# A change to a kernel

A Trainium2 kernel in raw Bass. Each change is traced through the code before it is run; then its result is given, and at the end why.

## The inputs

From the reference program:

~~~python
kernel_name = 'mk_perceiver_d1_seqx_r4_3c84a5'
~~~

The reference program's inputs, by name, type and shape:

~~~text
x: float32 [1, 128, 256]
ctx_1024: float32 [1, 12544, 256]
L0_xattn_Wq: float32 [256, 256]
L0_xattn_bq: float32 [256]
L0_xattn_Wk: float32 [256, 256]
L0_xattn_bk: float32 [256]
L0_xattn_Wv: float32 [256, 256]
L0_xattn_bv: float32 [256]
L0_xattn_Wo: float32 [256, 256]
L0_xattn_bo: float32 [256]
L0_attn_wg_w: float32 [256, 256]
L0_attn_wg_b: float32 [256]
L0_attn_wq_w: float32 [256, 256]
L0_attn_wq_b: float32 [256]
L0_attn_wk_w: float32 [256, 256]
L0_attn_wk_b: float32 [256]
L0_attn_wv_w: float32 [256, 256]
L0_attn_wv_b: float32 [256]
L0_attn_out_w: float32 [256, 256]
L0_attn_out_b: float32 [256]
L0_ffn_attn_norm_w: float32 [256]
L0_ffn_ffn_norm_w: float32 [256]
L0_ffn_wq: float32 [256, 256]
L0_ffn_wk: float32 [256, 256]
L0_ffn_wv: float32 [256, 256]
L0_ffn_wo: float32 [256, 256]
L0_ffn_router_w: float32 [256, 8]
L0_ffn_w1: float32 [8, 256, 512]
L0_ffn_w3: float32 [8, 256, 512]
L0_ffn_w2: float32 [8, 512, 256]
L0_ffn_freqs_cis: float32 [512, 16]
~~~

## The kernel

This version passes the check below. Parts that the changes do not touch are left out, as marked.

~~~python
from contextlib import ExitStack
import concourse.bass as bass
from concourse import mybir
F32 = mybir.dt.float32
F32R = mybir.dt.float32r
I32 = mybir.dt.int32
ALU = mybir.AluOpType
ACT = mybir.ActivationFunctionType
AX_X = mybir.AxisListType.X
P = 128
D = 256
DC = D // P
H = 16
HD = D // H
VW = HD + 1
PAIRS = H // 2
KEYS = 12544
BLOCKS = 7
CHUNKS = KEYS // P // BLOCKS
STEPS = CHUNKS // 2
HALF = CHUNKS // 2
GROUPS = 4
GH = H // GROUPS
EXPERTS = 8
INNER = 512
IC = INNER // P
SCALE = 0.25
MASKED = -4.0e9
EPS_LN, EPS_RMS, EPS_Z = 1e-5, 1e-6, 1e-6
WEIGHTS = ["xq", "xk", "xv", "xo", "aq", "ak", "av", "ag", "ao", "fq", "fk", "fv", "fo"]
BIASES = ["bxq", "bxk", "bxv", "bxo", "baq", "bak", "bav", "bag", "bao", "anw", "fnw"]
C_ID, C_BM, C_CA, C_HM, C_MM, C_LT = 0, 128, 256, 384, 392, 408
C_N = C_LT + EXPERTS * EXPERTS
COUNTING = [
    "ch_ready",
    "cl_ready",
    "kv_done",
    "kvf_ready",
    "kh_ready",
    "kl_ready",
    "val_ready",
    "kt_done",
    "kt_ready",
    "mx_done",
    "mx_read",
    "curmax_ready",
    "mparts_ready",
    "mt_done",
    "qmat_ready",
    "qmat1_ready",
    "bmax_ready",
    "sc_done",
    "exp_ready",
    "pv_done",
    "part_ready",
]
ONCE = [
    "pool_setup", "dve_ident", "dve_pvzero", "act_wkvh", "dve_wkvl",
    "dve_xn", "pe_xnT", "dve_xnT", "pe_q", "dve_qparts", "pe_qT", "dve_qmat", "act_qmat",
    "dve_dmax", "act_bw", "pe_partT", "dve_partT_read",
    "dve_att", "pe_attT", "dve_attT", "pe_xo",
    "dve_a_xn", "pe_a_xnT", "dve_a_xnT", "pe_a_proj", "dve_a_neg", "dve_a_vg", "act_a_exp", "dve_a_qkv",
    "pe_a_qT", "pe_a_kv", "dve_a_kvr", "pe_a_num", "dve_a_out", "pe_a_outT", "dve_a_outT", "pe_a_o",
    "dve_c_xn", "pe_c_xnT", "dve_c_xnT", "pe_c_proj", "dve_c_qk", "pe_c_qkT", "dve_c_kbd",
    "pe_c_scores", "dve_c_sub", "act_c_exp", "pe_c_pT", "dve_c_pT", "act_c_pT", "pe_c_pv",
    "dve_c_oT", "pe_c_o", "dve_c_att", "pe_c_attT", "dve_c_attT", "pe_c_proj_o",
    "dve_m_t", "pe_m_tT", "dve_m_tT", "pe_m_logits", "dve_m_sub", "act_m_exp", "dve_m_w",
    "pe_m_h1", "pe_m_h3", "act_m_sig", "dve_m_g", "pe_m_gT", "act_m_gT", "pe_m_down", "pe_m_all",
    "dve_fin",
]
LOADS = ["ld_x", "ld_const", "ld_q", "ld_kv", "ld_ctx0", "ld_ctx1", "ld_small", "ld_experts0",
         "ld_experts1", "ld_experts2", "ld_experts3", "experts_loaded", "stored"]
def perceiver_layer(nc, dr, out):
    ctx = ExitStack()
    with ctx:
        def sb(name, shape, dt=F32):
            return ctx.enter_context(nc.sbuf_tensor(name, shape, dt))
        S = {n: ctx.enter_context(nc.semaphore(n)) for n in COUNTING + ONCE + LOADS + ["dve_chain"]}
        x = sb("x_in", [P, D])
        w = {n: sb("w_" + n, [P, DC, D]) for n in WEIGHTS}
        router = sb("router", [P, DC, EXPERTS])
        bias = sb("bias", [P, len(BIASES), D])
        const = sb("const", [P, C_N])
        freqs = sb("freqs", [P, HD])
        ident_r = sb("ident_r", [P, P], F32R)
        ones = sb("ones", [P, 1])
        parts = sb("parts", [P, BLOCKS + 1, GROUPS * P])
        bmax = sb("bmax", [P, BLOCKS, H])
        small = sb("small", [P, 512])
        xn = sb("xn", [P, D])
        xnT = sb("xnT", [P, DC, P])
        ARENA = 142 * 1024
        at = [(nc.sbuf_base + 31) // 32 * 32]
        arena_end = at[0] + ARENA
        sb("arena", [P, ARENA // 4])
        arena_start = at[0]
        def place(name, shape, dt=F32):
            size = 4
            for n in shape[1:]:
                size *= n
            h = nc.alloc_sbuf_tensor_at(name, shape, dt, offset=at[0])
            at[0] += (size + 31) // 32 * 32
            assert at[0] <= arena_end, (name, at[0] - arena_end)
            return h
        kT = place("kT", [P, STEPS, PAIRS, 2 * P], F32R)
        ctxT = place("ctxT", [P, CHUNKS, DC, P])
        kparts = [place(f"kparts{i}", [P, PAIRS, P], F32R) for i in range(2)]
        val = place("val", [P, CHUNKS, H, VW])
        cparts = [place(f"cparts{i}", [P, 2, DC, P], F32R) for i in range(2)]
        wkv = place("wkv", [P, 2, DC, 2 * D], F32R)
        kvf = [place(f"kvf{i}", [P, 2, D]) for i in range(2)]
        kbias = place("kbias", [P, 2, D])
        probs = [place(f"probs{i}", [P, GH, P]) for i in range(GROUPS)]
        qmat = place("qmat", [P, H, P], F32R)
        qparts = place("qparts", [P, H, 96], F32R)
        stepmax = place("stepmax", [P, STEPS, H])
        curmax = place("curmax", [P, H])
        maxparts = place("maxparts", [P, P], F32R)
        at[0] = arena_start
        w3 = place("w3", [P, EXPERTS, DC, INNER])
        w1 = place("w1", [P, EXPERTS, DC, INNER])
        w2 = place("w2", [P, EXPERTS, IC, D])
        ta = place("ta", [P, 2 * D])
        tb = place("tb", [P, 2 * D])
        tc = place("tc", [P, 2 * D])
        sm = place("sm", [P, H, P])
        pT = place("pT", [P, H, P])
        kbd = place("kbd", [P, DC, H // DC, P])
        oT = place("oT", [P, GROUPS, P])
        vaug = place("vaug", [P, H, VW])
        kvr = place("kvr", [P, DC, P + H // DC])
        x1, x2, xl, hres = (place(n, [P, D]) for n in ("x1", "x2", "xl", "hres"))
        fin = place("fin", [P, D])
        share = place("share", [P, EXPERTS, 1])
        B = [ctx.enter_context(nc.psum_tensor(f"bank{i}", [P, 512], F32)) for i in range(8)]
        kv_bank, kt_bank, mx_bank, sc_bank, pv_bank = B[0], B[1], B[2:4], B[4:7], B[7]
        ident = const[:, C_ID:C_ID + P]
        def kv_of(b, j):
            odd = j % 2 == 1 if isinstance(b, int) and b == 0 else j % CHUNKS == 1
            return sc_bank[2] if odd else kv_bank
        def bv(first, n=1):
            i = BIASES.index(first)
            return bias[:, i:i + n, :]
        def per_head(v, n):
            return v.unsqueeze(2).broadcast_to([v.shape[0], v.shape[1], n])
        def over_heads(v, n):
            return v.unsqueeze(1).broadcast_to([v.shape[0], n, v.shape[1]])
        block = ctx.enter_context(nc.Block())
        @block.sync
        def _(sp):
            def ctx_load(b, half):
                if not isinstance(b, int) or b > 0:
                    sp.wait_ge(S["cl_ready"], b * CHUNKS - CHUNKS + HALF * (half + 1))
                sp.dma_start(ctxT[:, HALF * half:HALF * (half + 1), :, :],
                             dr["ctxT"][b, half]).then_inc(S[f"ld_ctx{half}"], 16)
            def weight(name):
                return w[name][:, :, :], dr["w_" + name].rearrange("(c p) n -> p c n", p=P)
            sp.dma_start(x[:, :], dr["x"]).then_inc(S["ld_x"], 16)
            sp.dma_start(*weight("xk")).then_inc(S["ld_kv"], 16)
            sp.dma_start(*weight("xv")).then_inc(S["ld_kv"], 16)
            sp.dma_start(const[:, :], dr["const"]).then_inc(S["ld_const"], 16)
            sp.dma_start(*weight("xq")).then_inc(S["ld_q"], 16)
            sp.dma_start(bias[:, :, :].rearrange("p n d -> p (n d)"), dr["biases"].partition_broadcast(P)
# ... lines 164 to 169 left out
            sp.dma_start(freqs[:, :], dr["freqs"][0:P, :]).then_inc(S["ld_small"], 16)
            with sp.Fori(1, BLOCKS, 1) as b:
                ctx_load(b, 0)
                ctx_load(b, 1)
            sp.wait_ge(S["pv_done"], BLOCKS * CHUNKS * GROUPS)
            sp.wait_ge(S["part_ready"], BLOCKS + 1)
            for e in range(0, EXPERTS, 2):
                for big, name in ((w1, "w1"), (w3, "w3")):
# ... lines 178 to 191 left out
        def _(pool):
# ... lines 193 to 200 left out
            def context_low(b, j):
                n = b * CHUNKS + j
                pool.wait_ge(S["ch_ready"], n + 1)
                pool.tensor_tensor(cparts[j % 2][:, 1, :, :], ctxT[:, j % CHUNKS, :, :],
                                   cparts[j % 2][:, 0, :, :].bitcast(F32), ALU.subtract
                                   ).then_inc(S["cl_ready"], 1)
            def low_parts(n, i):
                pool.wait_ge(S["kh_ready"], n + 1)
                pool.tensor_tensor(
                    kparts[i][:, :, 32:64],
                    kvf[i][:, 0, :].rearrange("p (a c) -> p a c", c=32),
                    kparts[i][:, :, 0:32].bitcast(F32), ALU.subtract).then_inc(S["kl_ready"], 1)
            def values(b, j):
                if not isinstance(b, int) or b > 0:
                    pool.wait_ge(S["pv_done"], b * (CHUNKS * GROUPS) - (CHUNKS - j - 1) * GROUPS)
                pool.tensor_tensor(
                    val[:, j, :, 0:HD],
                    kvf[j % 2][:, 1, :].rearrange("p (h d) -> p h d", d=HD),
                    bv("bxv")[:, 0, :].rearrange("p (h d) -> p h d", d=HD), ALU.add).then_inc(S["val_ready"], 1)
            def first_steps():
                for s in range(STEPS):
                    low_parts(2 * s + 1, 1)
                    values(0, 2 * s)
                    values(0, 2 * s + 1)
                    context_low(0, 2 * s + 4)
                    low_parts(2 * s + 2, 0)
                    if s < STEPS - 1:
                        context_low(0, 2 * s + 5)
            def steps(b, last):
                for s in range(STEPS):
                    if s > 0:
                        values(b, 2 * s - 1)
                    low_parts(b * CHUNKS + 2 * s + 1, 1)
                    if not (last and s == STEPS - 1):
                        context_low(b, 2 * s + 3)
                    values(b, 2 * s)
                    if not (last and s == STEPS - 1):
                        low_parts(b * CHUNKS + 2 * s + 2, 0)
                    if not (last and s >= STEPS - 2):
                        context_low(b, 2 * s + 4)
                values(b, CHUNKS - 1)
# ... lines 242 to 244 left out
            context_low(0, 2)
            context_low(0, 3)
            first_steps()
            with pool.Fori(1, BLOCKS - 1, 1) as b:
                steps(b, False)
            steps(BLOCKS - 1, True)
        @block.scalar
        def _(act):
            def context_high(b, j):
                n = b * CHUNKS + j
                act.wait_ge(S[f"ld_ctx{j % CHUNKS // HALF}"], (b + j // CHUNKS) * 16 + 16)
                if not isinstance(b, int) or n >= 2:
                    act.wait_ge(S["kv_done"], n - 1)
                act.activation(cparts[j % 2][:, 0, :, :], ctxT[:, j % CHUNKS, :, :], ACT.Copy
                               ).then_inc(S["ch_ready"], 1)
            act.wait_ge(S["ld_kv"], 32)
            for i, name in enumerate(("xk", "xv")):
                last = act.activation(wkv[:, 0, :, i * D:(i + 1) * D], w[name][:, :, :], ACT.Copy)
            last.then_inc(S["act_wkvh"], 1)
            context_high(0, 0)
            context_high(0, 1)
            act.wait_ge(S["pe_qT"], GROUPS)
            for g in (1, 3):
                act.activation(qmat[0:96, GH * g:GH * (g + 1), :],
                               B[2 + g][0:96, :].rearrange("p (h q) -> p h q", q=P), ACT.Copy
                               ).then_inc(S["act_qmat"], 1)
            def high_parts(n, i):
                act.wait_ge(S["kvf_ready"], n + 1)
                if not isinstance(n, int) or n >= 2:
                    act.wait_ge(S["kt_done"], 2 * n - 2)
                for seg in (0, 2):
                    last = act.activation(kparts[i][:, :, 32 * seg:32 * seg + 32],
                                          kvf[i][:, 0, :].rearrange("p (a c) -> p a c", c=32), ACT.Copy)
                last.then_inc(S["kh_ready"], 1)
            def keys_out(j, u):
                act.wait_ge(S["kt_done"], 2 * j + u + 1)
                act.activation(kT[:, j // 2, 4 * u:4 * u + 4, (j % 2) * P:(j % 2 + 1) * P],
                               kt_bank[:, :].rearrange("p (a k) -> p a k", k=P), ACT.Copy).then_inc(S["kt_ready"], 1)
            def max_rows(b):
                for h in range(GH, 2 * GH):
                    if h == GH:
                        act.wait_ge(S["mt_done"], b * 2 + 2)
                    last = act.activation(qmat[96:P, h, :], mx_bank[1][96:P, 0:P], ACT.Copy,
                                          scale=const[96:P, C_MM + h:C_MM + h + 1])
                last.then_inc(S["qmat1_ready"], 1)
            def part_out(c):
                act.activation(parts[:, c, :], pv_bank[:, :], ACT.Copy).then_inc(S["part_ready"], 1)
            def exponential(c, k):
                n = c * (CHUNKS * GROUPS) + k
                act.wait_ge(S["sc_done"], n + 1)
                if k >= GROUPS:
                    act.wait_ge(S["pv_done"], n - (GROUPS - 1))
                act.activation(probs[k % GROUPS][:, :, :],
                               sc_bank[k % 3][:, :].rearrange("p (h q) -> p h q", q=P), ACT.Exp
                               ).then_inc(S["exp_ready"], 1)
            def first_steps():
                for s in range(STEPS):
                    high_parts(2 * s + 1, 1)
                    context_high(0, 2 * s + 4)
                    keys_out(2 * s, 0)
                    keys_out(2 * s, 1)
                    high_parts(2 * s + 2, 0)
                    keys_out(2 * s + 1, 0)
                    if s < STEPS - 1:
                        context_high(0, 2 * s + 5)
                    keys_out(2 * s + 1, 1)
                max_rows(0)
            def steps(b, last):
                for s in range(STEPS):
                    k = 8 * s
                    exponential(b - 1, k)
                    if s == 0:
                        part_out(b - 1)
                    exponential(b - 1, k + 1)
                    if s > 0:
                        exponential(b - 1, k + 2)
                    high_parts(b * CHUNKS + 2 * s + 1, 1)
                    if s == 0:
                        exponential(b - 1, k + 2)
                    exponential(b - 1, k + 3)
                    if not (last and s == STEPS - 1):
                        context_high(b, 2 * s + 3)
                    for i in range(4, 7):
                        exponential(b - 1, k + i)
                    if not (last and s == STEPS - 1):
                        high_parts(b * CHUNKS + 2 * s + 2, 0)
                    exponential(b - 1, k + 7)
                    if not (last and s >= STEPS - 2):
                        context_high(b, 2 * s + 4)
                max_rows(b)
            act.wait_ge(S["pool_setup"], 1)
            high_parts(0, 0)
            context_high(0, 2)
            context_high(0, 3)
            first_steps()
            with act.Fori(1, BLOCKS - 1, 1) as b:
                steps(b, False)
            steps(BLOCKS - 1, True)
            for k in range(CHUNKS * GROUPS):
                exponential(BLOCKS - 1, k)
                if k == 0:
                    part_out(BLOCKS - 1)
                if k == 1:
                    act.wait_ge(S["dve_dmax"], 1)
                    act.activation(bmax[:, :, :], bmax[:, :, :], ACT.Exp).then_inc(S["act_bw"], 1)
            act.wait_ge(S["pv_done"], BLOCKS * CHUNKS * GROUPS)
            part_out(BLOCKS)
            act.wait_ge(S["dve_a_neg"], 1)
            act.activation(tc[:, :], tc[:, :], ACT.Exp).then_inc(S["act_a_exp"], 1)
            act.wait_ge(S["dve_a_vg"], 1)
            act.activation(tb[:, D:2 * D], tb[:, D:2 * D], ACT.Exp, scale=-1.0).then_inc(S["act_a_exp"], 1)
            for g in range(GROUPS):
                act.wait_ge(S["dve_c_sub"], g + 1)
                for h in range(GH * g, GH * (g + 1)):
                    last = act.activation(sm[:, h, :], sm[:, h, :], ACT.Exp, scale=SCALE,
                                          bias=small[:, 48 + h:49 + h])
                last.then_inc(S["act_c_exp"], 1)
            for g in (1, 3):
                act.wait_ge(S["pe_c_pT"], g + 1)
                act.activation(pT[:, GH * g:GH * (g + 1), :],
                               B[g][:, :].rearrange("p (h q) -> p h q", q=P), ACT.Copy).then_inc(S["act_c_pT"], 1)
            act.wait_ge(S["dve_m_sub"], 1)
            act.activation(small[:, 8:16], small[:, 8:16], ACT.Exp).then_inc(S["act_m_exp"], 1)
            def sigmoid(e, i):
                act.wait_ge(S["pe_m_h1"], e + 1)
                if not isinstance(e, int) or e >= 2:
                    act.wait_ge(S["dve_m_g"], e - 1)
                act.activation(sig[i], B[i][:, :], ACT.Sigmoid).then_inc(S["act_m_sig"], 1)
            def gated_out(e, i):
                act.wait_ge(S["pe_m_gT"], e + 1)
                if not isinstance(e, int) or e >= 2:
                    act.wait_ge(S["pe_m_down"], e - 1)
                act.activation(gT[i], B[4 + i][:, :], ACT.Copy).then_inc(S["act_m_gT"], 1)
            sig = [sm[:, 4 * i:4 * i + 4, :].rearrange("p a b -> p (a b)") for i in range(2)]
            gT = [pT[:, 4 * i:4 * i + 4, :].rearrange("p a b -> p (a b)") for i in range(2)]
            sigmoid(0, 0)
            sigmoid(1, 1)
            gated_out(0, 0)
            with act.Fori(1, EXPERTS // 2, 1) as m:
                for i in range(2):
                    sigmoid(m * 2 + i, i)
                    gated_out(m * 2 + (i - 1), 1 - i)
            gated_out(EXPERTS - 1, 1)
        @block.tensor
        def _(pe):
            def transpose_d(src, bank, done):
                for c in range(DC):
                    last = pe.transpose(bank[:, c * P:(c + 1) * P], src[:, c * P:(c + 1) * P], ident)
                last.then_inc(S[done], 1)
            def project(srcT, names, bank):
                for i, name in enumerate(names):
                    for c in range(DC):
                        last = pe.matmul(bank[:, i * D:(i + 1) * D], srcT[:, c, :], w[name][:, c, :],
                                         start=(c == 0), stop=(c == DC - 1))
                return last
            def keys_values(b, j, some=None):
                n = b * CHUNKS + j
                products = [(a, v, c) for a, v in ((0, 0), (1, 0), (0, 1)) for c in range(DC)]
                if some != 1:
                    pe.wait_ge(S["cl_ready"], n + 1)
                    if isinstance(b, int) and b == 0:
                        if j >= 2:
                            pe.wait_ge(S["kvf_ready"], n - 1)
                    elif j % CHUNKS == 2:
                        pe.wait_ge(S["kvf_ready"], n - 1)
                    elif j != 1 and j != CHUNKS + 1 and j > 0:
                        pe.wait_ge(S["kvf_ready"], n)
                bank = kv_of(b, j)
                for i, (a, v, c) in enumerate(products):
                    if some is None or i // (len(products) // 2) == some:
                        last = pe.matmul(bank[:, :], cparts[j % 2][:, a, c, :], wkv[:, v, c, :],
                                         start=(i == 0), stop=(i == len(products) - 1))
                if some != 0:
                    last.then_inc(S["kv_done"], 1)
            pe.wait_ge(S["ld_const"], 16)
            pe.wait_ge(S["dve_xn"], 1)
            transpose_d(xn, B[0], "pe_xnT")
            pe.wait_ge(S["dve_xnT"], 1)
            pe.wait_ge(S["ld_q"], 32)
            project(xnT, ["xq"], B[1]).then_inc(S["pe_q"], 1)
            pe.wait_ge(S["dve_wkvl"], 2)
            keys_values(0, 0)
            pe.wait_ge(S["dve_qparts"], 1)
            pe.wait_ge(S["dve_ident"], 1)
            pe.wait_ge(S["pool_setup"], 1)
            for g in range(GROUPS):
                for h in range(GH):
                    last = pe.transpose(B[2 + g][0:96, h * P:(h + 1) * P].bitcast(F32R), qparts[:, GH * g + h, :],
                                        ident_r[:, :])
                last.then_inc(S["pe_qT"], 1)
            def turn_keys(b, j, u):
                n = b * CHUNKS + j
                if u == 0:
                    pe.wait_ge(S["kl_ready"], n + 1)
                if u == 1 or not isinstance(b, int) or n > 0:
                    pe.wait_ge(S["kt_ready"], 2 * n + u)
                for p in range(PAIRS // 2):
                    last = pe.transpose(kt_bank[:, p * P:(p + 1) * P].bitcast(F32R),
                                        kparts[j % 2][:, u * (PAIRS // 2) + p, :], ident_r[:, :])
                last.then_inc(S["kt_done"], 1)
            def max_scores(b, s, v):
                m = b * (8 * STEPS) + (8 * s + v)
                pe.wait_ge(S["kt_ready"], b * (2 * CHUNKS) + 4 * s + (3 if v < 4 else 4))
                if not isinstance(b, int) or m >= 2:
                    pe.wait_ge(S["mx_read"], m - 1)
                for a in range(2):
                    last = pe.matmul(mx_bank[v % 2][:, a * 2 * P:(a + 1) * 2 * P], qmat[0:96, 2 * v + a, :],
                                     kT[0:96, s, v, :], start=True, stop=True)
                last.then_inc(S["mx_done"], 1)
            def turn_max(b):
                pe.wait_ge(S["mparts_ready"], b * 2 + 2)
                for i in range(2):
                    pe.transpose(mx_bank[i][:, 0:P].bitcast(F32R), maxparts[:, :], ident_r[:, :]
                                 ).then_inc(S["mt_done"], 1)
            def scores(c, k, kv=True):
                for k in (k, k + 1):
                    n, g = c * (CHUNKS * GROUPS) + k, k % GROUPS
                    if k == 1:
                        pe.wait_ge(S["qmat1_ready"], c + 1)
                    elif k < GROUPS:
                        pe.wait_ge(S["qmat_ready"], c * (GROUPS - 1) + max(1, g))
                    if k >= 3:
                        pe.wait_ge(S["exp_ready"], n - 2)
                    elif k == 2 and kv:
                        pe.wait_ge(S["kvf_ready"], c * CHUNKS + CHUNKS + 2)
                    j = k // GROUPS
                    for i in range(2):
                        p = 2 * g + i
                        last = pe.matmul(sc_bank[k % 3][:, i * 2 * P:(i + 1) * 2 * P],
                                         kT[:, j // 2, p, (j % 2) * P:(j % 2 + 1) * P],
                                         qmat[:, 2 * p:2 * p + 2, :], start=True, stop=True)
                    last.then_inc(S["sc_done"], 1)
            def weighted_values(c, k):
                for k in (k, k + 1):
                    j, g = k // GROUPS, k % GROUPS
                    if k == 0:
                        pe.wait_ge(S["part_ready"], c + 1)
                    pe.wait_ge(S["exp_ready"], c * (CHUNKS * GROUPS) + k + 1)
                    if g == 0:
                        pe.wait_ge(S["val_ready"], c * CHUNKS + (j + 1))
                    for r in range(GH):
                        last = pe.matmul(pv_bank[32 * r:32 * r + VW, g * P:(g + 1) * P], val[:, j, GH * g + r, :],
                                         probs[g][:, r, :], start=(k == 0), stop=(j == CHUNKS - 1),
                                         skip_group_check=True)
                    last.then_inc(S["pv_done"], 1)
            def quarter(b, s, i, first, last):
                k = 8 * s + 2 * i
                if not first:
                    scores(b - 1, k)
                if i > 0:
                    turn_keys(b, 2 * s + i // 2, i % 2)
                if not first and k > 0:
                    weighted_values(b - 1, k - 2)
                if i == 0:
                    turn_keys(b, 2 * s, 0)
                ms, v = (s, 2 * i - 4) if i >= 2 else (s - 1, 2 * i + 4)
                if ms >= 0 and i != 2:
                    max_scores(b, ms, v)
                if i == 0 and (s > 0 or first):
                    keys_values(b, 2 * s + (3 if first else 1))
                if i == 2:
                    j = 2 * s + (4 if first else 2)
                    project = first or s > 0 and not (last and s == STEPS - 1)
                    if project:
                        keys_values(b, j, 0)
                    max_scores(b, ms, v)
                    if project:
                        keys_values(b, j, 1)
                if ms >= 0:
                    max_scores(b, ms, v + 1)
            def steps(b, first, last):
                for s in range(STEPS):
                    for i in range(4):
                        quarter(b, s, i, first, last)
                if not (first or last):
                    keys_values(b, CHUNKS + 1, 0)
                max_scores(b, STEPS - 1, 4)
                if not (first or last):
                    keys_values(b, CHUNKS + 1, 1)
                max_scores(b, STEPS - 1, 5)
                if not first:
                    weighted_values(b - 1, 8 * STEPS - 2)
                max_scores(b, STEPS - 1, 6)
                max_scores(b, STEPS - 1, 7)
                if not (first or last):
                    keys_values(b, CHUNKS + 2)
                turn_max(b)
            keys_values(0, 1)
            keys_values(0, 2)
            pe.wait_ge(S["dve_pvzero"], 1)
            pe.wait_ge(S["dve_qmat"], 2)
            pe.wait_ge(S["act_qmat"], 2)
            steps(0, True, False)
            with pe.Fori(1, BLOCKS - 1, 1) as b:
                steps(b, False, False)
            steps(BLOCKS - 1, False, True)
            def turn_part(b):
                pe.wait_ge(S["part_ready"], b + 2)
                if b >= 2:
                    pe.wait_ge(S["dve_partT_read"], b - 1)
                for g in range(GROUPS):
                    last = pe.transpose(B[b % 2][:, g * P:(g + 1) * P], parts[:, b + 1, g * P:(g + 1) * P], ident)
                last.then_inc(S["pe_partT"], 1)
            for k in range(0, 8 * STEPS, 2):
                scores(BLOCKS - 1, k, False)
                if k % 8 == 4 and k // 8 < BLOCKS - 1:
                    turn_part(k // 8)
                if k > 0:
                    weighted_values(BLOCKS - 1, k - 2)
            weighted_values(BLOCKS - 1, 8 * STEPS - 2)
            turn_part(BLOCKS - 1)
            pe.wait_ge(S["dve_att"], 1)
            transpose_d(xn, B[0], "pe_attT")
            pe.wait_ge(S["dve_attT"], 1)
            pe.wait_ge(S["ld_small"], 16 * (len(WEIGHTS) - 3 + 2))
            project(xnT, ["xo"], B[1]).then_inc(S["pe_xo"], 1)
            pe.wait_ge(S["dve_a_xn"], 1)
            transpose_d(xn, B[0], "pe_a_xnT")
            pe.wait_ge(S["dve_a_xnT"], 1)
            project(xnT, ["aq", "ak"], B[1]).then_inc(S["pe_a_proj"], 1)
            project(xnT, ["av", "ag"], B[2]).then_inc(S["pe_a_proj"], 1)
            pe.wait_ge(S["dve_a_qkv"], 1)
            transpose_d(ta, B[3], "pe_a_qT")
            pe.wait_ge(S["dve_a_vg"], 1)
            for c in range(DC):
                pe.matmul(B[4][:, c * D:c * D + P], ta[:, D + c * P:D + (c + 1) * P], tb[:, c * P:(c + 1) * P],
                          start=True, stop=True)
                last = pe.matmul(B[4][:, c * D + P:c * D + P + 1], ta[:, D + c * P:D + (c + 1) * P], ones[:, :],
                                 start=True, stop=True)
            last.then_inc(S["pe_a_kv"], 1)
            pe.wait_ge(S["dve_a_kvr"], 1)
            for c in range(DC):
                last = pe.matmul(B[5][:, c * D:c * D + P + H // DC], xnT[:, c, :], kvr[:, c, :], start=True, stop=True)
            last.then_inc(S["pe_a_num"], 1)
            pe.wait_ge(S["dve_a_out"], 1)
            transpose_d(xn, B[0], "pe_a_outT")
            pe.wait_ge(S["dve_a_outT"], 1)
            project(xnT, ["ao"], B[1]).then_inc(S["pe_a_o"], 1)
            pe.wait_ge(S["dve_c_xn"], 1)
            transpose_d(xn, B[0], "pe_c_xnT")
            pe.wait_ge(S["dve_c_xnT"], 1)
            project(xnT, ["fq", "fk"], B[1]).then_inc(S["pe_c_proj"], 1)
            project(xnT, ["fv"], B[2]).then_inc(S["pe_c_proj"], 1)
            pe.wait_ge(S["dve_c_qk"], 1)
            for c in range(2 * DC):
                last = pe.transpose(B[3][:, c * P:(c + 1) * P], ta[:, c * P:(c + 1) * P], ident)
            last.then_inc(S["pe_c_qkT"], 1)
            for c in range(DC):
                pe.wait_ge(S["dve_c_kbd"], c + 1)
                for u in range(2):
                    pe.matmul(B[4 + 2 * c + u][:, :], xnT[:, c, :], kbd[:, c, GH * u:GH * (u + 1), :],
                              start=True, stop=True).then_inc(S["pe_c_scores"], 1)
            for g in range(GROUPS):
                pe.wait_ge(S["act_c_exp"], g + 1)
                for h in range(GH):
                    last = pe.transpose(B[g][:, h * P:(h + 1) * P], sm[:, GH * g + h, :], ident)
                last.then_inc(S["pe_c_pT"], 1)
            pe.wait_ge(S["dve_c_pT"], 2)
            pe.wait_ge(S["act_c_pT"], 2)
            for g in range(GROUPS):
                for r in range(GH):
                    last = pe.matmul(B[4][32 * r:32 * r + VW, g * P:(g + 1) * P], vaug[:, GH * g + r, :],
                                     pT[:, GH * g + r, :], start=True, stop=True)
            last.then_inc(S["pe_c_pv"], 1)
            pe.wait_ge(S["dve_c_oT"], 1)
            for g in range(GROUPS):
                last = pe.transpose(B[5][:, g * P:(g + 1) * P], oT[:, g, :], ident)
            last.then_inc(S["pe_c_o"], 1)
# ... lines 613 to 622 left out
            def up1(m, i):
                e = m * 2 + i
                pe.wait_ge(S["experts_loaded"], m + 1)
                if not isinstance(e, int) or e >= 2:
                    pe.wait_ge(S["dve_m_g"], e - 1)
                for c in range(DC):
                    last = pe.matmul(B[i][:, :], xnT[:, c, :], w1[:, e, c, :], start=(c == 0), stop=(c == DC - 1))
                last.then_inc(S["pe_m_h1"], 1)
            def up3(m, i):
                e = m * 2 + i
                for c in range(DC):
                    last = pe.matmul(B[2 + i][:, :], xnT[:, c, :], w3[:, e, c, :], start=(c == 0), stop=(c == DC - 1))
                last.then_inc(S["pe_m_h3"], 1)
            def turn(e, i):
                pe.wait_ge(S["dve_m_g"], e + 1)
                if not isinstance(e, int) or e >= 2:
                    pe.wait_ge(S["act_m_gT"], e - 1)
                for k in range(IC):
                    last = pe.transpose(B[4 + i][:, k * P:(k + 1) * P], sm[:, 8 + 4 * i + k, :], ident)
                last.then_inc(S["pe_m_gT"], 1)
            def down(e, i, first, final):
                pe.wait_ge(S["act_m_gT"], e + 1)
                for k in range(IC):
                    last = pe.matmul(B[6][:, 0:D], pT[:, 4 * i + k, :], w2[:, e, k, :],
                                     start=(first and k == 0), stop=(final and k == IC - 1))
                last.then_inc(S["pe_m_down"], 1)
                if final:
                    return last
# ... lines 651 to 666 left out
        def _(dve):
            links = [0]
            def link(ins):
                links[0] += 1
                ins.then_inc(S["dve_chain"], 1)
                dve.wait_ge(S["dve_chain"], links[0])
            def rsqrt(v, minus_half_v, y, tmp):
                link(dve.tensor_scalar(tmp.bitcast(I32), v.bitcast(I32), 1, None, ALU.logical_shift_right))
                link(dve.tensor_scalar(y.bitcast(I32), tmp.bitcast(I32), -1.0, float(0x5F3759DF), ALU.mult, ALU.add))
                for _ in range(3):
                    link(dve.scalar_tensor_tensor(tmp, y, y, minus_half_v, ALU.mult, ALU.mult))
                    link(dve.scalar_tensor_tensor(y, tmp, 1.5, y, ALU.add, ALU.mult))
            def layernorm(dst, src):
                link(dve.bn_stats(small[:, 0:6], src))
                link(dve.bn_aggr(small[:, 6:8], small[:, 0:6]))
                dve.tensor_scalar(small[:, 10:11], small[:, 7:8], EPS_LN, -0.5, ALU.add, ALU.mult)
                link(dve.tensor_scalar(small[:, 11:12], small[:, 7:8], EPS_LN, None, ALU.add))
                rsqrt(small[:, 11:12], small[:, 10:11], small[:, 8:9], small[:, 9:10])
                return dve.tensor_scalar(dst, src, small[:, 6:7], small[:, 8:9], ALU.subtract, ALU.mult)
            def rmsnorm(dst, src, weight, tmp):
                link(dve.tensor_tensor(tmp, src, src, ALU.mult))
                link(dve.tensor_reduce(small[:, 0:1], tmp, AX_X, ALU.add))
                dve.tensor_scalar(small[:, 4:5], small[:, 0:1], -0.5 / D, -0.5 * EPS_RMS, ALU.mult, ALU.add)
                link(dve.tensor_scalar(small[:, 1:2], small[:, 0:1], 1.0 / D, EPS_RMS, ALU.mult, ALU.add))
                rsqrt(small[:, 1:2], small[:, 4:5], small[:, 2:3], small[:, 3:4])
                return dve.scalar_tensor_tensor(dst, src, small[:, 2:3], weight, ALU.mult, ALU.mult)
            def turned(dst, bank, pe_signal, signal):
                dve.wait_ge(S[pe_signal], 1)
                dve.tensor_copy(dst[:, :, :], bank[:, 0:D].rearrange("p (c n) -> p c n", n=P)).then_inc(S[signal], 1)
# ... lines 696 to 724 left out
            for g in (0, 2):
                dve.wait_ge(S["pe_qT"], g + 1)
                dve.tensor_copy(qmat[0:96, GH * g:GH * (g + 1), :],
                                B[2 + g][0:96, :].rearrange("p (h q) -> p h q", q=P)).then_inc(S["dve_qmat"], 1)
            def kv_out(b, j):
                n, i = b * CHUNKS + j, j % 2
                dve.wait_ge(S["kv_done"], n + 1)
                if not isinstance(n, int) or n >= 2:
                    dve.wait_ge(S["val_ready"], n - 1)
                    dve.wait_ge(S["kl_ready"], n - 1)
                dve.tensor_tensor(kvf[i][:, :, :], kv_of(b, j)[:, :].rearrange("p (s n) -> p s n", s=2),
                                  kbias[:, :, :], ALU.add).then_inc(S["kvf_ready"], 1)
            def keys_out(b, j, u):
                dve.wait_ge(S["kt_done"], b * (2 * CHUNKS) + (2 * j + u + 1))
                dve.tensor_copy(kT[:, j // 2, 4 * u:4 * u + 4, (j % 2) * P:(j % 2 + 1) * P],
                                kt_bank[:, :].rearrange("p (a k) -> p a k", k=P)).then_inc(S["kt_ready"], 1)
            def step_max(b, s, v):
                dve.wait_ge(S["mx_done"], b * (8 * STEPS) + (8 * s + v + 1))
                dve.tensor_reduce(stepmax[:, s, 2 * v:2 * v + 2],
                                  mx_bank[v % 2][:, :].rearrange("p (a k) -> p a k", a=2), AX_X, ALU.max
                                  ).then_inc(S["mx_read"], 1)
            def block_max(b):
                dve.wait_ge(S["mx_read"], b * (8 * STEPS) + 8 * STEPS)
                dve.tensor_reduce(curmax[:, :], stepmax[:, :, :].rearrange("p s h -> p h s"), AX_X, ALU.max
                                  ).then_inc(S["curmax_ready"], 1)
                dve.wait_ge(S["curmax_ready"], b + 1)
                dve.tensor_scalar(maxparts[:, 96:96 + H], curmax[:, :], -1.0, None, ALU.mult
                                  ).then_inc(S["mparts_ready"], 1)
                dve.wait_ge(S["mparts_ready"], b * 2 + 1)
                dve.scalar_tensor_tensor(maxparts[:, 96 + H:P], curmax[:, :], -1.0,
                                         maxparts[:, 96:96 + H].bitcast(F32), ALU.mult, ALU.subtract
                                         ).then_inc(S["mparts_ready"], 1)
                dve.tensor_scalar(bmax[:, b, :], curmax[:, :], 1.0, None, ALU.mult).then_inc(S["bmax_ready"], 1)
            def max_rows(b, g):
                if g == 0:
                    dve.wait_ge(S["mt_done"], b * 2 + 1)
                dve.tensor_tensor(qmat[96:P, GH * g:GH * (g + 1), :],
                                  over_heads(mx_bank[0][96:P, 0:P], GH),
                                  per_head(const[96:P, C_MM + GH * g:C_MM + GH * (g + 1)], P), ALU.mult
                                  ).then_inc(S["qmat_ready"], 1)
            def quarter(b, s, i, first, last):
                if not first:
                    keys_out(b, 2 * s + i // 2, i % 2)
                ms, v = (s, 2 * i - 4) if i >= 2 else (s - 1, 2 * i + 4)
                if ms >= 0 and i != 2:
                    step_max(b, ms, v)
                if i == 0 and (s > 0 or first):
                    kv_out(b, 2 * s + (2 if first else 1))
                if i == 2:
                    step_max(b, ms, v)
                    if not (last and s == STEPS - 1):
                        kv_out(b, 2 * s + (3 if first else 2))
                if ms >= 0:
                    step_max(b, ms, v + 1)
            def steps(b, first, last):
                for s in range(STEPS):
                    for i in range(4):
                        quarter(b, s, i, first, last)
                for v in range(4, 8):
                    step_max(b, STEPS - 1, v)
                block_max(b)
                if not (first or last):
                    kv_out(b, CHUNKS + 1)
                for g in (0, 2, 3):
                    max_rows(b, g)
            kv_out(0, 0)
            kv_out(0, 1)
            steps(0, True, False)
            with dve.Fori(1, BLOCKS - 1, 1) as b:
                steps(b, False, False)
            steps(BLOCKS - 1, False, True)
            dve.wait_ge(S["bmax_ready"], BLOCKS)
            link(dve.tensor_reduce(small[:, 16:32], bmax[:, :, :].rearrange("p b h -> p h b"), AX_X, ALU.max))
            dve.tensor_tensor(bmax[:, :, :], bmax[:, :, :], over_heads(small[:, 16:32], BLOCKS), ALU.subtract
                              ).then_inc(S["dve_dmax"], 1)
            dve.wait_ge(S["act_bw"], 1)
            merged = parts[:, 0, 0:H * VW].rearrange("p (h v) -> p h v", v=VW)
            piece = small[:, 224:224 + H * VW].rearrange("p (h v) -> p h v", v=VW)
            for b in range(BLOCKS):
                dve.wait_ge(S["pe_partT"], b + 1)
                bank = B[b % 2][:, :].rearrange("p (h v) -> p h v", v=32)[:, :, 0:VW]
                ins = dve.tensor_tensor(merged if b == 0 else piece, bank, per_head(bmax[:, b, :], VW), ALU.mult)
                ins.then_inc(S["dve_partT_read"], 1)
                dve.wait_ge(S["dve_partT_read"], b + 1)
# ... lines 809 to 876 left out
            for c in range(DC):
                dve.tensor_tensor(kbd[:, c, :, :], over_heads(B[3][:, D + c * P:D + (c + 1) * P], H // DC),
                                  per_head(const[:, C_HM:C_HM + H // DC], P), ALU.mult).then_inc(S["dve_c_kbd"], 1)
            for g in range(GROUPS):
                s4 = sm[:, GH * g:GH * (g + 1), :]
                dve.wait_ge(S["pe_c_scores"], g + 1)
                link(dve.tensor_tensor(s4, B[4 + g][:, :].rearrange("p (h k) -> p h k", k=P),
                                       over_heads(const[:, C_CA:C_CA + P], GH), ALU.add))
                link(dve.tensor_reduce(small[:, 16 + GH * g:16 + GH * (g + 1)], s4, AX_X, ALU.max))
                dve.tensor_scalar(small[:, 48 + GH * g:48 + GH * (g + 1)], small[:, 16 + GH * g:16 + GH * (g + 1)],
                                  -SCALE, None, ALU.mult).then_inc(S["dve_c_sub"], 1)
            for g in (0, 2):
                dve.wait_ge(S["pe_c_pT"], g + 1)
                dve.tensor_copy(pT[:, GH * g:GH * (g + 1), :],
                                B[g][:, :].rearrange("p (h q) -> p h q", q=P)).then_inc(S["dve_c_pT"], 1)
            dve.wait_ge(S["pe_c_pv"], 1)
# ... lines 893 to 905 left out
            E = EXPERTS
# ... lines 907 to 926 left out
            def gated(e, i):
                sig = sm[:, 4 * i:4 * i + 4, :].rearrange("p a b -> p (a b)")
                g = sm[:, 8 + 4 * i:12 + 4 * i, :].rearrange("p a b -> p (a b)")
                dve.wait_ge(S["act_m_sig"], e + 1)
                if not isinstance(e, int) or e >= 2:
                    dve.wait_ge(S["pe_m_gT"], e - 1)
                dve.tensor_tensor(sig, sig, B[i][:, :], ALU.mult).then_inc(S["dve_m_w"], 1)
                dve.wait_ge(S["dve_m_w"], e + 1)
                dve.wait_ge(S["pe_m_h3"], e + 1)
                dve.scalar_tensor_tensor(g, sig, share[:, e, :], B[2 + i][:, :], ALU.mult, ALU.mult
                                         ).then_inc(S["dve_m_g"], 1)
# ... lines 938 to 944 left out
MATRICES = {"w_xq": ("L0_xattn_Wq", True), "w_xk": ("L0_xattn_Wk", True), "w_xv": ("L0_xattn_Wv", True),
# ... lines 946 to 950 left out
VECTORS = {"bxq": "L0_xattn_bq", "bxk": "L0_xattn_bk", "bxv": "L0_xattn_bv", "bxo": "L0_xattn_bo",
           "baq": "L0_attn_wq_b", "bak": "L0_attn_wk_b", "bav": "L0_attn_wv_b", "bag": "L0_attn_wg_b",
           "bao": "L0_attn_out_b", "anw": "L0_ffn_attn_norm_w", "fnw": "L0_ffn_ffn_norm_w"}
def constants(np):
    c = np.zeros((P, C_N), np.float32)
    i = np.arange(P)
    c[:, C_ID:C_ID + P] = np.eye(P)
    c[:, C_BM:C_BM + P] = i[:, None] // HD == i[None, :] // HD
    c[:, C_CA:C_CA + P] = np.where(i[:, None] >= i[None, :], 0.0, MASKED)
    c[:, C_HM:C_HM + P // HD] = i[:, None] // HD == np.arange(P // HD)[None, :]
    c[96:, C_MM:C_MM + H] = np.arange(32)[:, None] % H == np.arange(H)[None, :]
    e = np.arange(EXPERTS)
    c[:, C_LT:] = (e[None, :] < e[:, None]).reshape(1, -1)
    return c
def kernel(**inputs):
# ... lines 966 to 969 left out
    arrays = {"x": np.asarray(inputs["x"]).reshape(P, D), "const": constants(np)}
    c = np.asarray(inputs["ctx_1024"]).reshape(BLOCKS, 2, HALF, P, DC, P)
    arrays["ctxT"] = c.transpose(0, 1, 5, 2, 4, 3).reshape(BLOCKS, 2, P, HALF * DC * P)
    for name, (given, turned) in MATRICES.items():
        a = np.asarray(inputs[given])
        arrays[name] = a.T if turned else a
    arrays["biases"] = np.concatenate([np.asarray(inputs[VECTORS[name]]) for name in BIASES])
    arrays = {n: np.ascontiguousarray(a) for n, a in arrays.items()}
    dr = {n: nc.dram_tensor(f"in_{n}", a.shape, mybir.dt.from_np(a.dtype), kind="ExternalInput").ap()
          for n, a in arrays.items()}
    out = nc.dram_tensor("out", (P, D), F32, kind="ExternalOutput").ap()
# ... lines 981 to 984 left out
~~~

## The check

Each version is built for the chip and then run in the instruction-level simulator with its race detector on. The run must end, and the outputs must be finite and agree with the reference within bounds. A version can fail by a data race, a semaphore race, a deadlock, NaN or inf, wrong values, a read of memory that it has not written, or a refusal by the build. The simulator fills memory that was never written with NaN and refuses most reads of bytes that still belong to an earlier tile.

## Change 1, to the kernel above

~~~diff
--- before.py
+++ after.py
@@ -21,6 +21,7 @@
 HALF = CHUNKS // 2
 GROUPS = 4
 GH = H // GROUPS
+PROBS = 6
 EXPERTS = 8
 INNER = 512
 IC = INNER // P
@@ -89,7 +90,7 @@
         small = sb("small", [P, 512])
         xn = sb("xn", [P, D])
         xnT = sb("xnT", [P, DC, P])
-        ARENA = 142 * 1024
+        ARENA = 146 * 1024
         at = [(nc.sbuf_base + 31) // 32 * 32]
         arena_end = at[0] + ARENA
         sb("arena", [P, ARENA // 4])
@@ -110,7 +111,7 @@
         wkv = place("wkv", [P, 2, DC, 2 * D], F32R)
         kvf = [place(f"kvf{i}", [P, 2, D]) for i in range(2)]
         kbias = place("kbias", [P, 2, D])
-        probs = [place(f"probs{i}", [P, GH, P]) for i in range(GROUPS)]
+        probs = [place(f"probs{i}", [P, GH, P]) for i in range(PROBS)]
         qmat = place("qmat", [P, H, P], F32R)
         qparts = place("qparts", [P, H, 96], F32R)
         stepmax = place("stepmax", [P, STEPS, H])
@@ -292,9 +293,9 @@
             def exponential(c, k):
                 n = c * (CHUNKS * GROUPS) + k
                 act.wait_ge(S["sc_done"], n + 1)
-                if k >= GROUPS:
-                    act.wait_ge(S["pv_done"], n - (GROUPS - 1))
-                act.activation(probs[k % GROUPS][:, :, :],
+                if k >= PROBS:
+                    act.wait_ge(S["pv_done"], n - (PROBS - 1))
+                act.activation(probs[k % PROBS][:, :, :],
                                sc_bank[k % 3][:, :].rearrange("p (h q) -> p h q", q=P), ACT.Exp
                                ).then_inc(S["exp_ready"], 1)
             def first_steps():
@@ -407,7 +408,9 @@
                             pe.wait_ge(S["kvf_ready"], n - 1)
                     elif j % CHUNKS == 2:
                         pe.wait_ge(S["kvf_ready"], n - 1)
-                    elif j != 1 and j != CHUNKS + 1 and j > 0:
+                    elif j == CHUNKS + 1:
+                        pe.wait_ge(S["exp_ready"], b * (CHUNKS * GROUPS) - 2)
+                    else:
                         pe.wait_ge(S["kvf_ready"], n)
                 bank = kv_of(b, j)
                 for i, (a, v, c) in enumerate(products):
@@ -475,7 +478,7 @@
                                          qmat[:, 2 * p:2 * p + 2, :], start=True, stop=True)
                     last.then_inc(S["sc_done"], 1)
             def weighted_values(c, k):
-                for k in (k, k + 1):
+                for k in range(k, k + 4):
                     j, g = k // GROUPS, k % GROUPS
                     if k == 0:
                         pe.wait_ge(S["part_ready"], c + 1)
@@ -484,7 +487,7 @@
                         pe.wait_ge(S["val_ready"], c * CHUNKS + (j + 1))
                     for r in range(GH):
                         last = pe.matmul(pv_bank[32 * r:32 * r + VW, g * P:(g + 1) * P], val[:, j, GH * g + r, :],
-                                         probs[g][:, r, :], start=(k == 0), stop=(j == CHUNKS - 1),
+                                         probs[k % PROBS][:, r, :], start=(k == 0), stop=(j == CHUNKS - 1),
                                          skip_group_check=True)
                     last.then_inc(S["pv_done"], 1)
             def quarter(b, s, i, first, last):
@@ -493,8 +496,8 @@
                     scores(b - 1, k)
                 if i > 0:
                     turn_keys(b, 2 * s + i // 2, i % 2)
-                if not first and k > 0:
-                    weighted_values(b - 1, k - 2)
+                if not first and k > 0 and i % 2 == 0:
+                    weighted_values(b - 1, k - 4)
                 if i == 0:
                     turn_keys(b, 2 * s, 0)
                 ms, v = (s, 2 * i - 4) if i >= 2 else (s - 1, 2 * i + 4)
@@ -523,7 +526,7 @@
                     keys_values(b, CHUNKS + 1, 1)
                 max_scores(b, STEPS - 1, 5)
                 if not first:
-                    weighted_values(b - 1, 8 * STEPS - 2)
+                    weighted_values(b - 1, 8 * STEPS - 4)
                 max_scores(b, STEPS - 1, 6)
                 max_scores(b, STEPS - 1, 7)
                 if not (first or last):
@@ -549,9 +552,9 @@
                 scores(BLOCKS - 1, k, False)
                 if k % 8 == 4 and k // 8 < BLOCKS - 1:
                     turn_part(k // 8)
-                if k > 0:
-                    weighted_values(BLOCKS - 1, k - 2)
-            weighted_values(BLOCKS - 1, 8 * STEPS - 2)
+                if k > 0 and k % 4 == 0:
+                    weighted_values(BLOCKS - 1, k - 4)
+            weighted_values(BLOCKS - 1, 8 * STEPS - 4)
             turn_part(BLOCKS - 1)
             pe.wait_ge(S["dve_att"], 1)
             transpose_d(xn, B[0], "pe_attT")
~~~

### Trace

1. Hunks in order.
 - `PROBS = 6`: a new constant.
 - `ARENA`: 142 to 146 KiB.
 - `probs`: 4 to 6 tiles, which moves `qmat`, `qparts`, `stepmax`, `curmax` and `maxparts` up by 4096 bytes.
 - `exponential`: slot `k % PROBS`, wait on `pv_done` from k = 6.
 - `keys_values`: j == CHUNKS + 1 now waits on `exp_ready`; every other j that reaches the end waits `kvf_ready` n.
 - `weighted_values`: four k per call, slot `k % PROBS`.
 - `quarter`: called only at i = 0 and 2 with k - 4. `steps` and the final loop get matching tails.

2. Space. CHUNKS = 14 and STEPS = 7.
 - First layout: kT 57344, ctxT 14336, kparts 8192, val 15232, cparts 4096, wkv 8192, kvf 4096, kbias 2048, probs 12288, qmat 8192, qparts 6144, stepmax 448, curmax 64, maxparts 512. The sum is 141184, under 149504 (and under the old 145408).
 - Second layout: 98304 for w1 to w3, 6144, 8192 × 3, 2048, 1088 × 2, 4096, 1024 and 32 make 138400. Both asserts hold.
 - Whole SBUF: x 1024, weights 26624, router 64, bias 11264, const 1888, freqs 64, ident_r 512, ones up to 32, parts 16384, bmax 448, small 2048, xn 1024, xnT 1024 make 62400. With the arena the total is 211904.
 - The Trainium skill's SBUF page gives about 208 KiB usable, which is 212992. That leaves 1088 bytes for whatever the builder places first. It is tight, but nothing printed exceeds it.

3. Does the 4096-byte shift make a second-phase tile overwrite a live first-phase one? `x1` now starts at 133248, inside `qmat` (125824 to 134016). Expert loads wait `pv_done` 392 and `part_ready` 8. The printed merge loop on DVE waits `pe_partT` up to 7, and the seventh `turn_part` is issued after every score and weighted value. The first writes of `x1` and its neighbours are in left-out lines; their names place them after the merge.

4. Coverage of `weighted_values`. At k = 8s + 2i:
 - s=0, i=2 covers 0..3.
 - s=1, i=0 has k=8 and covers 4..7.
 - s=6, i=2 has k=52 and covers 48..51.
 - The tail call `8 * STEPS - 4` covers 52..55.

 The final loop does 0..3 at k=4, up to 48..51 at k=52, then 52..55. Each k comes once and in the old order, so `start=(k == 0)` on bank 7 and the `part_ready` wait act as before.

5. Slot reuse. `exponential` at k=6 overwrites slot 0 of k=0 and waits `pv_done` 56c + 6 - 5 = 56c + 1, exactly k=0's increment. At k=55 it waits 56c + 50, so k=49 is finished, and 49 and 55 both use slot 1.

 Are k = 0..5 of block c safe, with no `pv_done` wait? 56 % 6 = 2, so slot 0 was last read by k=54 of c-1, slot 1 by 55 and slots 2..5 by 50..53. `exponential` waits `sc_done` n + 1. PE issues `scores(c, k)` after `weighted_values(c-1, 52)`, and the tensor page states that matmuls start and complete in program order. The increment therefore follows all those reads.

6. Score banks. `scores` at k ≥ 3 waits `exp_ready` n - 2, so k - 3 has been read. k = 0 and 1 of the next block reuse banks last read by exponentials 54 and 55. The tail call waits `exp_ready` up to 56(c+1), which covers both. In the last block, `kv=False` leaves k=2 without the `kvf_ready` wait; bank 6 was last read by exponential 53 of block 5, under the same tail wait.

7. `keys_values(b, 15)` writes `sc_bank[2]`. The removed call at s=6, i=3 used to wait for exponential 53. Is that protection lost? The last k with k % 3 == 2 is 53. The new wait `b * 56 - 2` = 56(b-1) + 54 means exponentials 0..53 of block b-1 are finished. It closes exactly that gap. The bank's earlier kv result is covered by the `kvf_ready` wait in `scores` at k=2.

8. Which j reach the `else` for b ≥ 1? The calls give 3, 5..13, 4..14, 15 and 16. 16 takes `j % CHUNKS == 2`, 15 takes the new branch, and the rest wait `kvf_ready` n as before. Values 0 and 1 come only as literal b = 0.

9. Other users of the moved waits. `values(b, j)` needs k = 4j+3 of block b-1. For j = 2s that still completes at i=2 of step s, and for j = 2s-1 at i=0; those were the old places. The `kT` rewrite hangs on `turn_keys` after the scores, untouched. In the final loop `turn_part(0)` at k=4 now precedes `weighted_values(0..3)`. Its banks 0 and 1 were already released, by `kl_ready` in `turn_keys` and `kt_ready` in `max_scores`, and `part_ready` 2 came long before.

10. Deadlock. `scores` k+1 needs exponential k-2, which needs pv through k-8.
 - Before `scores` at i=0 or 2, pv is issued through k-5; at i=1 or 3, through k-3.
 - `weighted_values(k-4..k-1)` needs exponential k-1, hence pv through k-7, already issued.
 - On ACT, exponential 8s+2 sits ahead of `high_parts(2s+1)` and needs pv 8s-4, from i=0. That i=0 call needs only exponential 8s-1 and old values.
 - Exponential 8s+6 sits ahead of `high_parts(2s+2)` and needs pv 8s, from i=2, which needs exponential 8s+3, old values and, at s=0, `part_ready`.
 - The new `exp_ready` wait needs exponentials 52 and 53, behind `high_parts` chunk 13 and `context_high(b, 15)`. Those need kv chunk 13, issued at s=6, i=0; pv through 47 is issued there too.
 - Final loop: `scores` 4 and 5 need exponential 2, and call 0..3 needs exponential 3; neither waits on pv. The tail needs exponential 55, hence pv 49, already issued.

 No cycle appears.

11. Semaphores. `exp_ready` is raised only by ACT and `pv_done` only by PE, each in one stream, so the new wait has a single source.

12. Weighing. The riskiest new access is the kv write into `sc_bank[2]` at j=15, closed by `exp_ready` at `b * (CHUNKS * GROUPS) - 2`. Slot reuse across blocks closes by PE order. What remains is the SBUF total, about 900 bytes under the limit, and the unseen lines. The forecast is that the version passes.

Verdict before the run: it passes the check (chance of passing: 90 in 100).

### Result

The version passed the check.

## Why change 1 passed

A near version failed with a data race:

~~~text
PsumBankConflict: PSUM bank conflict (core 0): PE WRITE(bank6) and the earlier Activation READ(bank6) both use PSUM bank 6, partitions 0-31, and nothing orders them: the earlier instruction is Activation instruction #177 and engine PE is only synchronized with Activation instructions through #176.
Prior Instruction I-1127 : ACT Activation wait:S[pv_done]>=R[Activation_tmp_1071] out=[dt.float32@probs5_65_set:[[512, 128], [1, 512]]] in=[dt.float32@bank6_set:[[512, 128], [1, 512]], 0, 1, 0] func=ActivationFunctionType.Exp  update:S[exp_ready]++1
[cut]
~~~

From that version to this one:

~~~diff
--- before.py
+++ after.py
@@ -409,5 +409,7 @@
                     elif j % CHUNKS == 2:
                         pe.wait_ge(S["kvf_ready"], n - 1)
-                    elif j != 1 and j != CHUNKS + 1 and j > 0:
+                    elif j == CHUNKS + 1:
+                        pe.wait_ge(S["exp_ready"], b * (CHUNKS * GROUPS) - 2)
+                    else:
                         pe.wait_ge(S["kvf_ready"], n)
                 bank = kv_of(b, j)
~~~

The weakest place is the first half of `keys_values(b, CHUNKS + 1, 0)`, a PE write into `sc_bank[2]`, which is bank 6. With 56 exponentials per block, the last exponential to read that bank is k = 53 (53 % 3 = 2), and it writes slot 53 % 6 = 5.

Before the change, `weighted_values(b - 1, k - 2)` at k = 54 waited on `exp_ready` for k = 53. Batching by four moves k = 52 and 53 to the tail call, which comes after the kv write. `scores` at k = 55 waits only up to exponential 52.

The near version waits at this j for `cl_ready` but for neither `kvf_ready` nor `exp_ready`, and its message fits: the Activation instruction reads `bank6` and writes `probs5`, and PE is synchronized through #176 but not #177. That matches exponentials 52 and 53; the mapping to k is by inference.

The line that holds is `pe.wait_ge(S["exp_ready"], b * (CHUNKS * GROUPS) - 2)`. Its value is 56(b-1) + 54, so exponentials 0 to 53 have finished. The deciding rule, that two engines may not touch one bank and quadrant unordered, comes from the message, and the Trainium skill's PSUM page says the same of the chip.

The trace in hindsight. Step 7 decided it: it found the lost wait, named exponential 53 and recounted the new one as 56(b-1) + 54, and the near version's message bears it out.

One phrase in step 10 is false: "exponential 8s+2 sits ahead of `high_parts(2s+1)`". At s = 0 the code issues `exponential(b - 1, k + 2)` after `high_parts`. That exponential, k = 2, has no `pv_done` wait, so the deadlock argument stands.

The space totals recount: 141184, 138400 and 211904 bytes. Step 3 rested on left-out lines for the first writes of `x1`. The pass settles the doubts over space, slot reuse and deadlock for the simulated run.

To carry over. When waits inside a consumer call are batched or moved later, list every other instruction on that queue that relied on them, and check that the last reader of each shared PSUM bank is still waited for before the bank's next write.
